# Final combine of the routed expert rows: both gathers and the residual summed in one SBUF buffer by DMA, with the last normalisation split across engines and its store cut in two

A Trainium2 kernel in raw Bass, reviewed for correctness before it was run.

## The reference

~~~python
import numpy as np
import jax
import jax.numpy as jnp
def _softmax(x, axis=-1):
    return jax.nn.softmax(x, axis=axis)
def _gelu(x):
    return jax.nn.gelu(x, approximate=True)
def _silu(x):
    return jax.nn.silu(x)
def _sigmoid(x):
    return jax.nn.sigmoid(x)
def _layernorm(x, axis=-1, eps=1e-05):
    m = jnp.mean(x, axis=axis, keepdims=True)
    v = jnp.var(x, axis=axis, keepdims=True)
    return (x - m) / jnp.sqrt(v + eps)
def _scatter_add(tgt, idx, src, axis=0):
    return tgt.at[idx].add(src)
def _segment_sum(src, seg, n):
    return jax.ops.segment_sum(src, seg, n)
kernel_name = 'mk_seq_postln_d1_jaxref_r4_cd425a'
def setup_inputs(seed: int=0):
    np.random.seed(seed)
    _w = jnp.asarray
    def _L0_attn_setup():
        import jax, jax.numpy as jnp
        import numpy as np
        D_MODEL = 256
        N_LAYERS = 2
        D_STATE = 64
        D_CONV = 4
        EXPAND = 2
        D_INNER = EXPAND * D_MODEL
        HEADDIM = D_STATE
        NHEADS = D_INNER // HEADDIM
        CONV_DIM = D_INNER + 2 * D_STATE
        D_IN_PROJ = 2 * D_INNER + 2 * D_STATE + NHEADS
        EPS = 1e-05
        def _layernorm(x, w, b):
            m = x.mean(-1, keepdims=True)
            v = ((x - m) ** 2).mean(-1, keepdims=True)
            return (x - m) * jax.lax.rsqrt(v + EPS) * w + b
        def _mamba2(u, in_w, conv_w, conv_b, dt_bias, A_log, Dp, rms_w, out_w):
            b, l, _ = u.shape
            zxbcdt = u @ in_w.T
            z, xBC, dt = jnp.split(zxbcdt, [D_INNER, D_INNER + CONV_DIM], axis=-1)
            dt = jax.nn.softplus(dt + dt_bias)
            xBC = jnp.transpose(xBC, (0, 2, 1))
            xBC = jax.lax.conv_general_dilated(xBC, conv_w[:, None, :], (1,), [(D_CONV - 1, 0)], dimension_numbers=('NCH', 'OIH', 'NCH'), feature_group_count=CONV_DIM)
            xBC = jnp.transpose(xBC, (0, 2, 1)) + conv_b
            xBC = jax.nn.silu(xBC)
            xh, Bm, Cm = jnp.split(xBC, [D_INNER, D_INNER + D_STATE], axis=-1)
            xh = xh.reshape(b, l, NHEADS, HEADDIM)
            A = -jnp.exp(A_log)
            dA = jnp.exp(dt * A)
            def step(state, inputs):
                dA_t, dt_t, x_t, B_t, C_t = inputs
                state = dA_t[:, :, None, None] * state + (dt_t[:, :, None] * x_t)[..., None] * B_t[:, None, None, :]
                y_t = jnp.einsum('bhpn,bn->bhp', state, C_t)
                return (state, y_t)
            xs = (jnp.moveaxis(dA, 1, 0), jnp.moveaxis(dt, 1, 0), jnp.moveaxis(xh, 1, 0), jnp.moveaxis(Bm, 1, 0), jnp.moveaxis(Cm, 1, 0))
            init = jnp.zeros((b, NHEADS, HEADDIM, D_STATE), u.dtype)
            _, ys = jax.lax.scan(step, init, xs)
            y = jnp.moveaxis(ys, 0, 1) + Dp[None, None, :, None] * xh
            y = y.reshape(b, l, D_INNER)
            y = y * jax.nn.silu(z)
            y = y * jax.lax.rsqrt(jnp.mean(y * y, -1, keepdims=True) + EPS) * rms_w
            return y @ out_w.T
        key = jax.random.key(seed)
        ks = jax.random.split(key, 8)
        B, L = (2, 1024)
        return {'x': jax.random.normal(ks[0], (B, L, D_MODEL), jnp.float32), 'ln_w': jnp.ones((N_LAYERS, D_MODEL), jnp.float32), 'ln_b': jnp.zeros((N_LAYERS, D_MODEL), jnp.float32), 'in_proj_w': jax.random.normal(ks[1], (N_LAYERS, D_IN_PROJ, D_MODEL), jnp.float32) * D_MODEL ** (-0.5), 'conv_w': jax.random.normal(ks[2], (N_LAYERS, CONV_DIM, D_CONV), jnp.float32) * D_CONV ** (-0.5), 'conv_b': jnp.zeros((N_LAYERS, CONV_DIM), jnp.float32), 'dt_bias': jax.random.normal(ks[3], (N_LAYERS, NHEADS), jnp.float32) * 0.5, 'A_log': jnp.log(jax.random.uniform(ks[4], (N_LAYERS, NHEADS), jnp.float32, 1.0, 16.0)), 'D': jnp.ones((N_LAYERS, NHEADS), jnp.float32), 'rms_w': jnp.ones((N_LAYERS, D_INNER), jnp.float32), 'out_proj_w': jax.random.normal(ks[5], (N_LAYERS, D_MODEL, D_INNER), jnp.float32) * D_INNER ** (-0.5)}
    _L0_attn_in = _L0_attn_setup()
    def _L0_ffn_setup():
        import jax, jax.numpy as jnp
        import numpy as np
        D_MODEL = 256
        NUM_EXPERTS = 8
        TOP_K = 2
        B, S = (1, 512)
        key = jax.random.key(seed)
        ks = jax.random.split(key, 8)
        sd = 1.0 / np.sqrt(D_MODEL)
        x = jax.random.normal(ks[0], (B, S, D_MODEL), dtype=jnp.float32)
        gate_w = jax.random.normal(ks[1], (D_MODEL, NUM_EXPERTS), dtype=jnp.float32) * sd
        gate_b = jnp.zeros((NUM_EXPERTS,), dtype=jnp.float32)
        w1 = jax.random.normal(ks[2], (NUM_EXPERTS, D_MODEL, 8 * D_MODEL), dtype=jnp.float32) * sd
        b1 = jnp.zeros((NUM_EXPERTS, 8 * D_MODEL), dtype=jnp.float32)
        w2 = jax.random.normal(ks[3], (NUM_EXPERTS, 4 * D_MODEL, D_MODEL), dtype=jnp.float32) * (1.0 / np.sqrt(4 * D_MODEL))
        b2 = jnp.zeros((NUM_EXPERTS, D_MODEL), dtype=jnp.float32)
        return {'x': x, 'gate_w': gate_w, 'gate_b': gate_b, 'w1': w1, 'b1': b1, 'w2': w2, 'b2': b2}
    _L0_ffn_in = _L0_ffn_setup()
    _d = {'L0_attn_x': _L0_attn_in['x'], 'L0_attn_ln_w': _L0_attn_in['ln_w'], 'L0_attn_ln_b': _L0_attn_in['ln_b'], 'L0_attn_in_proj_w': _L0_attn_in['in_proj_w'], 'L0_attn_conv_w': _L0_attn_in['conv_w'], 'L0_attn_conv_b': _L0_attn_in['conv_b'], 'L0_attn_dt_bias': _L0_attn_in['dt_bias'], 'L0_attn_A_log': _L0_attn_in['A_log'], 'L0_attn_D': _L0_attn_in['D'], 'L0_attn_rms_w': _L0_attn_in['rms_w'], 'L0_attn_out_proj_w': _L0_attn_in['out_proj_w'], 'L0_ffn_gate_w': _L0_ffn_in['gate_w'], 'L0_ffn_gate_b': _L0_ffn_in['gate_b'], 'L0_ffn_w1': _L0_ffn_in['w1'], 'L0_ffn_b1': _L0_ffn_in['b1'], 'L0_ffn_w2': _L0_ffn_in['w2'], 'L0_ffn_b2': _L0_ffn_in['b2']}
    _x0 = _d['L0_attn_x']
    _d['L0_attn_x'] = jax.random.normal(jax.random.fold_in(jax.random.key(seed), 1), (8, 512, 256), dtype=_x0.dtype)
    del _x0
    return _d
def reference(L0_attn_x, L0_attn_ln_w, L0_attn_ln_b, L0_attn_in_proj_w, L0_attn_conv_w, L0_attn_conv_b, L0_attn_dt_bias, L0_attn_A_log, L0_attn_D, L0_attn_rms_w, L0_attn_out_proj_w, L0_ffn_gate_w, L0_ffn_gate_b, L0_ffn_w1, L0_ffn_b1, L0_ffn_w2, L0_ffn_b2):
    def _L0_attn_ref(x, ln_w, ln_b, in_proj_w, conv_w, conv_b, dt_bias, A_log, D, rms_w, out_proj_w):
        import jax, jax.numpy as jnp
        import numpy as np
        D_MODEL = 256
        N_LAYERS = 2
        D_STATE = 64
        D_CONV = 4
        EXPAND = 2
        D_INNER = EXPAND * D_MODEL
        HEADDIM = D_STATE
        NHEADS = D_INNER // HEADDIM
        CONV_DIM = D_INNER + 2 * D_STATE
        D_IN_PROJ = 2 * D_INNER + 2 * D_STATE + NHEADS
        EPS = 1e-05
        def _layernorm(x, w, b):
            m = x.mean(-1, keepdims=True)
            v = ((x - m) ** 2).mean(-1, keepdims=True)
            return (x - m) * jax.lax.rsqrt(v + EPS) * w + b
        def _mamba2(u, in_w, conv_w, conv_b, dt_bias, A_log, Dp, rms_w, out_w):
            b, l, _ = u.shape
            zxbcdt = u @ in_w.T
            z, xBC, dt = jnp.split(zxbcdt, [D_INNER, D_INNER + CONV_DIM], axis=-1)
            dt = jax.nn.softplus(dt + dt_bias)
            xBC = jnp.transpose(xBC, (0, 2, 1))
            xBC = jax.lax.conv_general_dilated(xBC, conv_w[:, None, :], (1,), [(D_CONV - 1, 0)], dimension_numbers=('NCH', 'OIH', 'NCH'), feature_group_count=CONV_DIM)
            xBC = jnp.transpose(xBC, (0, 2, 1)) + conv_b
            xBC = jax.nn.silu(xBC)
            xh, Bm, Cm = jnp.split(xBC, [D_INNER, D_INNER + D_STATE], axis=-1)
            xh = xh.reshape(b, l, NHEADS, HEADDIM)
            A = -jnp.exp(A_log)
            dA = jnp.exp(dt * A)
            def step(state, inputs):
                dA_t, dt_t, x_t, B_t, C_t = inputs
                state = dA_t[:, :, None, None] * state + (dt_t[:, :, None] * x_t)[..., None] * B_t[:, None, None, :]
                y_t = jnp.einsum('bhpn,bn->bhp', state, C_t)
                return (state, y_t)
            xs = (jnp.moveaxis(dA, 1, 0), jnp.moveaxis(dt, 1, 0), jnp.moveaxis(xh, 1, 0), jnp.moveaxis(Bm, 1, 0), jnp.moveaxis(Cm, 1, 0))
            init = jnp.zeros((b, NHEADS, HEADDIM, D_STATE), u.dtype)
            _, ys = jax.lax.scan(step, init, xs)
            y = jnp.moveaxis(ys, 0, 1) + Dp[None, None, :, None] * xh
            y = y.reshape(b, l, D_INNER)
            y = y * jax.nn.silu(z)
            y = y * jax.lax.rsqrt(jnp.mean(y * y, -1, keepdims=True) + EPS) * rms_w
            return y @ out_w.T
        h = x
        for i in range(N_LAYERS):
            res = h
            h = _layernorm(h, ln_w[i], ln_b[i])
            h = _mamba2(h, in_proj_w[i], conv_w[i], conv_b[i], dt_bias[i], A_log[i], D[i], rms_w[i], out_proj_w[i])
            h = h + res
        return h
    def _L0_ffn_ref(x, gate_w, gate_b, w1, b1, w2, b2):
        import jax, jax.numpy as jnp
        import numpy as np
        D_MODEL = 256
        NUM_EXPERTS = 8
        TOP_K = 2
        B, S = (1, 512)
        gate_logits = jnp.einsum('bsd,de->bse', x, gate_w) + gate_b
        weights, indices = jax.lax.top_k(gate_logits, TOP_K)
        weights = jax.nn.softmax(weights, axis=-1)
        h = jnp.einsum('bsd,edh->ebsh', x, w1) + b1[:, None, None, :]
        xh, gh = jnp.split(h, 2, axis=-1)
        act = jax.nn.silu(gh) * xh
        out_e = jnp.einsum('ebsf,efd->ebsd', act, w2) + b2[:, None, None, :]
        out_e = jnp.transpose(out_e, (1, 2, 0, 3))
        sel = jnp.take_along_axis(out_e, indices[..., None], axis=2)
        return jnp.sum(sel * weights[..., None], axis=2)
    x = L0_attn_x
    x = _layernorm(x + _L0_attn_ref(x, L0_attn_ln_w, L0_attn_ln_b, L0_attn_in_proj_w, L0_attn_conv_w, L0_attn_conv_b, L0_attn_dt_bias, L0_attn_A_log, L0_attn_D, L0_attn_rms_w, L0_attn_out_proj_w), axis=-1)
    x = _layernorm(x + _L0_ffn_ref(x, L0_ffn_gate_w, L0_ffn_gate_b, L0_ffn_w1, L0_ffn_b1, L0_ffn_w2, L0_ffn_b2), axis=-1)
    return x
_drawn_inputs = setup_inputs
def setup_inputs(seed=0):
    import zlib
    import numpy as np
    out = dict(_drawn_inputs(seed))
    spreads = {'L0_attn_ln_w': (1.0, 0.2),
     'L0_attn_ln_b': (0.0, 0.1),
     'L0_attn_conv_b': (0.0, 0.1),
     'L0_attn_D': (1.0, 0.2),
     'L0_attn_rms_w': (1.0, 0.2),
     'L0_ffn_gate_b': (0.0, 0.1),
     'L0_ffn_b1': (0.0, 0.1),
     'L0_ffn_b2': (0.0, 0.1)}
    factors = {}
    for name, (base, spread) in spreads.items():
        noise = np.random.default_rng([zlib.crc32(name.encode()), seed]).standard_normal(out[name].shape)
        drawn = base * np.exp(spread * noise) if base else spread * noise
        out[name] = jnp.asarray(drawn.astype(out[name].dtype))
    for name, factor in factors.items():
        out[name] = (out[name] * factor).astype(out[name].dtype)
    return out
~~~

## The kernel before

This version passed the check below.

Parts that the change does not touch are left out, as marked.

~~~python
from contextlib import ExitStack
import concourse.bass as bass
from concourse import mybir
F32 = mybir.dt.float32
F16 = mybir.dt.float16
I32 = mybir.dt.int32
U32 = mybir.dt.uint32
ALU = mybir.AluOpType
ACT = mybir.ActivationFunctionType
AX = mybir.AxisListType
P = 128
NB, T, D = 8, 512, 256
NK = T // P
KD = D // P
NH, HD, DS = 8, 64, 64
DI = NH * HD
NCT = DI // P
NC = NCT + 1
TAPS = 4
DPROJ = 2 * DI + 2 * DS + NH
OX, OBC, ODT = DI, 2 * DI, 2 * DI + 2 * DS
EPS = 1e-5
NE, FF = 8, 1024
NF = FF // P
NTOK = NB * T
NTILE = NTOK // P
W1N, W2N = KD * 2 * FF, NF * D
WEX = W1N + W2N
S1, S2 = 16.0, 32.0
SG = 2.0
PASSES = ((0, 0), (0, 1), (1, 0))
QROWS = NTOK + P
DUMMY = NE * QROWS
QW = D + 3
W_OTHER, W_MORE, E_MIN = D, D + 1, D + 2
WB = 3
NJ = (2 * NTOK) // P + NE - 1
NRUN = NJ
NJ += -NJ % WB
NJT = NJ + WB
NGRP = NRUN // WB
NLEFT = NRUN - NGRP * WB
assert NLEFT == WB - 1
LG = NK
CLEAR_STEPS = 10
CLEAR = (NJ - NTILE) // CLEAR_STEPS
assert CLEAR * CLEAR_STEPS == NJ - NTILE
PLAIN = ["dt", "c4", "c0", "c1", "c2", "c3", "z0", "z1", "z2", "ln0", "ln1", "z3"]
WITH3 = ["dt", "c4", "c0", "c1", "c2", "c3", "t0", "t1", "z0", "lg", "z1", "z2", "rk", "ln0", "ln1", "z3"]
FIRST = ["ln0", "ln1"] + PLAIN[:-3] + ["ln0n", "ln1n", "z3"]
ONLY3 = ["t0", "t1", "lg", "rk"]
LAST_HB = 109
USES = {"a0": -1, "a1": 1, "o0": 2, "a2": 3, "o1": 4, "a3": 5, "o2": 6, "o3": 8}
CONV_ORDER = ["c4", "c0", "c1", "c2", "c3"]
MAMBA_UNITS = 2 * NB
NCOUNT_Z = 2 * (NK - 1)
def at_least(eng, sem, count):
    if isinstance(count, int) and count <= 0:
        return
    eng.wait_ge(sem, count)
class Chain:
    def __init__(self, eng, sem, per, unit):
        self.eng, self.sem, self.base, self.per, self.n = eng, sem, per * unit, per, 0
# ... lines 64 to 69 left out
def quarter(n):
    a, b = n * WEX // 4, (n + 1) * WEX // 4
    cuts = [a, W1N, b] if a < W1N < b else [a, b]
    return [(u, v, S1 if v <= W1N else S2) for u, v in zip(cuts, cuts[1:])]
class Step:
    def __init__(self, u, half, layer, parity, fills, half_base, first=False, last=False, s3=False):
        self.u, self.h, self.layer, self.q = u, half, layer, parity
        self.fills, self.hb = fills, half_base
        self.first, self.last, self.s3 = first, last, s3
        self.epilogue = isinstance(u, int) and u >= MAMBA_UNITS
        self.next_layer = 1 if (layer == 1 or (isinstance(u, int) and u == NB - 1)) else 0
    def fill(self, name):
        p = self.fills.index(name)
        return p % 2, self.hb + p // 2
class Chunk:
    def __init__(self, st, k):
        ahead = 1 if k == NK else 0
        self.k, self.u = k % NK, st.u + ahead
        self.q = (st.q + ahead) % 2
        self.kq, self.n = k % 2, NK * self.u + self.k
        self.layer = st.next_layer if ahead else st.layer
        self.u6, self.st = (NCOUNT_Z * self.u), st
    def use(self, kind):
# ... lines 93 to 98 left out
        return 8 * self.u + off
def schedule(eng, prologue, first, plain, routed, final, epilogue):
    prologue(Step(-1, -1, 0, 1, FIRST, 0))
    first(Step(0, 0, 0, 0, PLAIN, 7, first=True))
    with eng.Fori(0, 3) as i:
        for r in range(2):
# ... lines 105 to 114 left out
def build(nc, x, w_in, conv_w, conv_b, ln_w, ln_b, dt_bias, a_log, d_skip, rms_w, w_out,
          gate_w, gate_b, w_exp, b1, b2, out):
    h1 = nc.dram_tensor("h1", [NB, T, D], F32, kind="Internal").ap()
    hx = nc.dram_tensor("hx", [NB, T, D], F32, kind="Internal").ap()
    x1_rows = nc.dram_tensor("x1_rows", [NTOK, D], F32, kind="Internal").ap()
    queue = nc.dram_tensor("queue", [DUMMY + 4 * P, QW], F32, kind="Internal").ap()
    step_rows = nc.dram_tensor("step_rows", [2, NK * NH, P], F32, kind="Internal").ap()
    answer = nc.dram_tensor("answer", [NJ * P, D], F32, kind="Internal").ap()
    ctx = ExitStack()
    with ctx:
        def sb(name, shape, dt=F32):
            return ctx.enter_context(nc.sbuf_tensor(name, shape, dt))
        def sem(name):
            return ctx.enter_context(nc.semaphore(name))
# ... lines 129 to 146 left out
        ARENA = 50400
        arena = sb("arena", [P, ARENA])
        def carver():
            at = [0]
            def carve(*shape, dt=F32, peek=False):
# ... lines 152 to 164 left out
                elif len(shape) == 3:
                    ap = ap.rearrange("p (a b c) -> p a b c", a=shape[0], b=shape[1])
                elif len(shape) == 4:
                    ap = ap.rearrange("p (a b c d) -> p a b c d", a=shape[0], b=shape[1], c=shape[2])
                return ap
            return carve
        carve = carver()
# ... lines 172 to 226 left out
        cnt, moved = carve(NE), carve(NE - 1)
        behind, shift = carve(NTILE, NE - 1), carve(NTILE)
        rows_u = carve(NTILE, 2)
        nt, end = carve(NE), carve(NE)
        tcmp = carve(NE, NTILE)
        j128 = carve(NTILE)
        cmp_, cmp_nt = carve(NJT, NE), carve(NJT, NE)
        ej, stj, usedj, tmpj = carve(NJT), carve(NJT), carve(NJT), carve(NJT)
        plan_f = carve(3 * NJT + 2 * NE + WB)
        plan_i = carve(3 * NJT + 2 * NE + WB, dt=I32)
        fst, fmv = carve(NB, LG, 6), carve(NB, LG, 2)
        fve, fsd, frs, fnb = carve(NB, LG), carve(NB, LG), carve(NB, LG), carve(NB, LG)
        total = carve(NTILE, D)
        rows_lh = carve(2, NTILE)
        slot_lh = carve(2, NTILE, dt=U32)
        n7, t7, need_f = carve(NB), carve(NB), carve(NB * WB)
        need_i = carve(NB * WB, dt=I32)
        cmp7, cmpj = carve(NB, NTILE), carve(NB, NJ)
        high = carve(NTILE, D)
        pa = [ctx.enter_context(nc.psum_tensor(f"pa{i}", [P, T], F32)) for i in range(2)]
        pe_ = [ctx.enter_context(nc.psum_tensor(f"pe{i}", [P, T], F32)) for i in range(2)]
        pt = ctx.enter_context(nc.psum_tensor("pt", [P, T], F32))
        pm = ctx.enter_context(nc.psum_tensor("pm", [P, T], F32))
        py = ctx.enter_context(nc.psum_tensor("py", [P, T], F32))
        pz = ctx.enter_context(nc.psum_tensor("pz", [P, T], F32))
        CBT, IDENT4 = pe_[0][:, 0:P], pe_[1]
        def scratch(first, *shape):
            n = 1
            for s in shape:
                n *= s
            ap = pe_[0][:, P + first:P + first + n]
            return ap.rearrange("p (a b) -> p a b", a=shape[0]) if len(shape) == 2 else ap
        TOP_F, BEST = scratch(0, NK, 2), scratch(8, NK)
        E_GT, SIGN = scratch(12, NK), scratch(16, NK)
        MORE, SLOT = scratch(20, NK), scratch(24, NK, 2)
        POS = scratch(32, NK, NE)
        CS, STEP, BTR = pm[:, 0:3 * NK * NH], pm[0:NK * NH, P:2 * P], pm[:, 0:NK * DS]
        OUT = pm[:, T - D:T]
# ... lines 265 to 321 left out
        xh_ready, x_done = sem("xh_ready"), sem("x_done")
        high0 = sem("high0")
        bias_ready = sem("bias_ready")
        glu_done = [sem("glu_done0"), sem("glu_done1")]
        hi_done = [sem("hi_done0"), sem("hi_done1")]
        high_w = sem("high_w")
        uf_ready, ul_ready = sem("uf_ready"), sem("ul_ready")
        gh_ready = sem("gh_ready")
        late_w = sem("late_w")
        xq_in = [sem(f"xq_in{i}") for i in range(WB)]
        f_t_full, f_t_free = sem("f_t_full"), sem("f_t_free")
        f_full = [sem(f"f_full{i}") for i in range(4)]
        silu_done = [sem("silu_done0"), sem("silu_done1")]
        act_done = sem("act_done")
        o_full, o_ready = sem("o_full"), sem("o_ready")
        ans_out = [sem(f"ans_out{i}") for i in range(WB)]
        c_plan = sem("c_plan")
        need_ready = sem("need_ready")
        x1_back = sem("x1_back")
        f_sum = sem("f_sum")
        got = [sem(f"got{b}") for b in range(NB)]
        f_var, f_rs, f_out = sem("f_var"), sem("f_rs"), sem("f_out")
        w_half, w_ready, b_ready = sem("w_half"), sem("w_ready"), sem("b_ready")
        f_scale = sem("f_scale")
        cleared = sem("cleared")
        slots_ready = sem("slots_ready")
        low_got = sem("low_got")
        out_done = sem("out_done")
        c_fin = sem("c_fin")
        N_PARAMS = 12
        N_CONSTS = 1
        GATE, VALUE, GLU = [pe_[0], pe_[1]], [pa[0], pa[1]], [pm, pz]
        def rows(dram, b):
            return dram[b].rearrange("(k p) d -> p k d", p=P)
        def over_p(ap, k=None):
            return ap.unsqueeze(2).to_broadcast([ap.shape[0], NH, HD])
        block = ctx.enter_context(nc.Block())
        @block.sync
        def _(sp):
            def turned(v):
                if v == 0:
                    return 1, 1
                return 0, 1 + 6 * v if v <= 10 else 69 + 8 * (v - 11)
            def load_hln(w):
                q = w % 2
# ... lines 367 to 369 left out
                if w < NB:
                    sp.dma_start(hln[:, q], rows(x, w)).then_inc(hln_in[q], 16)
                else:
                    b = min(w - NB, NB - 1)
                    sp.wait_ge(stored[b % 2], 16 * (b // 2 + 1) + 16)
                    sp.dma_start(hln[:, q], rows(h1, b)).then_inc(hln_in[q], 16)
            load_hln(0)
            n_params = [0]
            def param(dst, src):
                sp.dma_start(dst, src).then_inc(params, 16)
                n_params[0] += 1
            for dst, src in ((lnw, ln_w), (lnb, ln_b)):
                param(dst[:, 0:NB], src[:, 0:1].to_broadcast([P, NB, KD]))
                param(dst[:, NB:2 * NB + 1], src[:, 1:2].to_broadcast([P, NB + 1, KD]))
            param(dtb, dt_bias.unsqueeze(0).to_broadcast([P, 2, NH]))
            param(aneg, a_log.unsqueeze(0).to_broadcast([P, 2, NH]))
# ... lines 386 to 398 left out
            for s in range(2):
                row = DUMMY + (2 + s) * P
                sp.dma_start(queue[row:row + P, :], zeros[:, :]).then_inc(stored[s], 16)
            def store_steps(v):
                sp.wait_ge(ex_ready, v + 1)
# ... lines 404 to 413 left out
            for u in range(MAMBA_UNITS + 1):
                q = u % 2
                if u < MAMBA_UNITS:
                    at_least(sp, h_ready, u - 1)
                    if u >= 2:
                        sp.wait_ge(hx_out[q], 16 * (min(u - 2, NB - 2 + q) // 2 + 1))
                    sp.dma_start(hres[:, q], rows(x, u) if u < NB else rows(hx, u - NB)).then_inc(hres_in[q], 16)
                if 1 <= u <= NB:
                    sp.wait_ge(h_ready, u)
# ... lines 423 to 429 left out
                if 2 <= u < 2 + CLEAR_STEPS:
                    a, b = NTILE + (u - 2) * CLEAR, NTILE + (u - 1) * CLEAR
                    sp.dma_start(answer[a * P:b * P, :].rearrange("(j p) d -> p j d", p=P),
                                 zeros[:, 0:D].unsqueeze(1).to_broadcast([P, CLEAR, D])).then_inc(cleared, 16)
                if u > NB:
                    b = u - 1 - NB
                    sp.wait_ge(x1_ready, b + 1)
                    sp.dma_start(x1_rows[b * T:(b + 1) * T, :].rearrange("(k p) d -> p k d", p=P),
                                 x1b[:, 1 - q, :, 0:D]).then_inc(stored[1 - q], 16)
                if u + 3 <= MAMBA_UNITS:
# ... lines 440 to 444 left out
            for e in range(NE):
                end_e = sp.value_load(plan_i[0:1, 3 * NJT + e:3 * NJT + e + 1], min_val=0, max_val=NTOK)
                sp.dma_start(queue[bass.ds(end_e + e * QROWS, P), :], zeros[:, :]).then_inc(padded, 16)
            sp.wait_ge(padded, 16 * NE)
            for s in range(2):
                sp.wait_ge(scattered[s], 16 * 2 * NK * (NB // 2) + 16)
                sp.wait_ge(stored[s], 16 * NB + 16)
            def load_rows(i, r):
                row = sp.value_load(plan_i[0:1, bass.ds(WB * i + r, 1)], min_val=0, max_val=DUMMY + (WB - 1) * P)
                sp.dma_start(xq[:, r % WB], queue[bass.ds(row, P), :]).then_inc(xq_in[r % WB], 16)
            sp.wait_ge(cleared, 16 * CLEAR_STEPS)
            for r in range(WB):
                load_rows(0, r)
            sp.dma_start(b1a, b1).then_inc(bias_in, 16)
            sp.dma_start(b2a, b2.unsqueeze(0).to_broadcast([P, NE, D])).then_inc(bias_in, 16)
            def swap_rows(i, r):
                sp.wait_ge(w_ready, WB * i + (r + 1))
                sp.sem_inc(hop, 1)
                load_rows(i + 1, r)
                sp.wait_ge(o_ready, WB * i + (r + 2))
                sp.sem_inc(hop, 1)
                sp.dma_start(answer[bass.ds((WB * i + r) * P, P), :], yt[:, r]).then_inc(ans_out[r], 16)
            with sp.Fori(0, NGRP) as i:
                for r in range(WB):
                    swap_rows(i, r)
            for r in range(NLEFT):
                swap_rows(NGRP, r)
            for b in range(NB):
                sp.wait_ge(f_out, b + 1)
                sp.dma_start(out[b * T:(b + 1) * T, :].rearrange("(k p) d -> p k d", p=P),
                             total[:, b * NK:(b + 1) * NK]).then_inc(out_done, 16)
            sp.wait_ge(out_done, 16 * NB)
        @block.tensor
        def _(pe):
            def fill(st, name, product):
                bank, before = st.fill(name)
                at_least(pe, a_free[bank], before)
                product(pa[bank]).then_inc(a_full[bank], 1)
            def s1_fill(st, name):
                l, vq = st.next_layer, 1 - st.q
                v = st.u + 1
                passes = [(d, ab) for d in range(KD) for ab in PASSES]
                if name[:2] == "ln":
                    d, ahead = int(name[2]), not (st.u == -1 and len(name) == 3) if isinstance(st.u, int) else True
                    w, wq = (st.u + 2, st.q) if ahead else (0, 0)
                    if d == 0:
                        pe.wait_ge(ln_done, w + 1)
                    def go(bank):
                        for k in range(NK):
                            ins = pe.transpose(bank[:, k * P:(k + 1) * P], hln[:, wq, k, d * P:(d + 1) * P], ident[:, :])
# ... lines 495 to 507 left out
                elif name[0] == "c":
                    c = int(name[1])
                    def go(bank):
# ... lines 511 to 513 left out
                        return ins
                else:
                    k = int(name[1])
                    def go(bank):
# ... lines 518 to 522 left out
            def s3_fill(st, name):
# ... lines 524 to 532 left out
                elif name == "lg":
# ... lines 534 to 536 left out
                    def go(bank):
# ... lines 538 to 541 left out
                        return ins
                else:
                    pe.wait_ge(oh_ready, st.u - NB)
                    def go(bank):
# ... lines 546 to 551 left out
            def do_fills(st, names):
                for n in names:
                    if n in ONLY3:
                        s3_fill(st, n)
                    else:
                        s1_fill(st, n)
            def chunk_a(c):
# ... lines 559 to 634 left out
            def prologue(st):
# ... lines 636 to 652 left out
                do_fills(st, ["z3"])
            def first(st):
                c = [Chunk(st, k) for k in range(NK + 1)]
                chunk_a(c[1])
# ... lines 657 to 821 left out
            schedule(pe, prologue, first, plain, routed, final, epilogue)
            def part(p, hl, first, n):
                return w_split[:, bass.ds(p, 1), hl, first:first + n].rearrange("p a b -> p (a b)")
            def experts(i):
# ... lines 826 to 895 left out
        def _(act_e):
# ... lines 897 to 1008 left out
            def prologue(st):
# ... lines 1010 to 1032 left out
                z_silu(st, 3)
            def first(st):
                c = [Chunk(st, k) for k in range(NK + 1)]
                chunk_a(c[1])
# ... lines 1037 to 1203 left out
            high_in(0)
            schedule(e, prologue, first, plain, routed, final, epilogue)
            def rows_out(i, r):
                e.wait_ge(f_t_full, WB * i + (r + 1))
                e.activation(xh[:, r % WB].rearrange("p d t -> p (d t)"), pt[:, 0:KD * P], ACT.Copy).then_inc(xh_ready, 1)
            def gate(i, r, half, ex_):
# ... lines 1210 to 1213 left out
                for f in range(4):
                    ff = NF + 4 * half + f
                    ins = e.activation(sg[:, half, f, :], GATE[half][:, f * P:(f + 1) * P], ACT.Silu,
                                       bias=b1a[:, bass.ds(ex_, 1), ff], scale=1.0 / S1)
                ins.then_inc(silu_done[half], 1)
            def high_part(i, r, half):
# ... lines 1220 to 1222 left out
            def tile(i, r):
                ex_ = e.value_load(plan_i[0:1, bass.ds(WB * i + (r + NJT), 1)], min_val=0, max_val=NE - 1)
                rows_out(i, r + 1)
                gate(i, r, 0, ex_)
# ... lines 1227 to 1230 left out
                e.sem_inc(hop, 1)
                e.activation(b_row[:, r], b2a[:, bass.ds(ex_, 1), :].rearrange("p o d -> p (o d)"), ACT.Copy,
                             scale=w_row[:, r:r + 1]).then_inc(b_ready, 1)
            e.wait_ge(plan_done, 1)
            rows_out(0, 0)
            e.wait_ge(bias_ready, 1)
            for r in range(WB):
                tile(0, r)
            with e.Fori(1, NGRP) as i:
                for r in range(WB):
                    tile(i, r)
            for r in range(NLEFT):
                tile(NGRP, r)
            def root(b):
                e.wait_ge(f_var, b + 1)
                e.activation(fsd[:, b], fve[:, b], ACT.Sqrt).then_inc(f_rs, 1)
            def normalise(b):
                e.wait_ge(f_scale, b + 1)
                for k in range(LG):
                    row = total[:, b * LG + k]
                    ins = e.activation(row, row, ACT.Identity, scale=frs[:, b, k:k + 1], bias=fnb[:, b, k:k + 1])
                ins.then_inc(f_out, 1)
            root(0)
            for b in range(1, NB):
                root(b)
                normalise(b - 1)
            normalise(NB - 1)
        @block.vector
        def _(dve):
            def ln_stats(w, hw, wq):
                ch = Chain(dve, c_dve1, 2, w)
                dve.wait_ge(hln_in[wq], 16 * (hw + 1))
                for k in range(NK):
                    ins = dve.bn_stats(st6[:, k, :], hln[:, wq, k, :])
                ch.link(ins)
                dve.sem_inc(hop, 1)
                for k in range(NK):
# ... lines 1268 to 1270 left out
                at_least(dve, ln_rs, w)
                dve.tensor_scalar(nm, mv[:, :, 0], -1.0, None, ALU.mult)
                dve.tensor_scalar(ve, mv[:, :, 1], EPS, None, ALU.add).then_inc(ln_var, 1)
            def wait_fill(st, name):
                bank, before = st.fill(name)
# ... lines 1276 to 1309 left out
            def end_b(st):
                wq = 1 - st.q
                dve.wait_ge(srs_ready, st.u)
                dve.wait_ge(out_free, NK * st.u)
                dve.wait_ge(hres_in[wq], 16 * ((st.h + 1) if wq == 0 else st.h))
                for k in range(NK):
                    ins = dve.scalar_tensor_tensor(ob[:, wq, k, :], ob[:, wq, k, :], srs[:, k:k + 1],
                                                   hres[:, wq, k, :], ALU.mult, ALU.add)
                ins.then_inc(h_ready, 1)
            def end_add(st):
                wq = 1 - st.q
                dve.wait_ge(h_scaled, st.u - NB)
                dve.wait_ge(hres_in[wq], 16 * ((st.h + 1) if wq == 0 else st.h))
                dve.tensor_tensor(ob[:, wq], ob[:, wq], hres[:, wq], ALU.add).then_inc(h_ready, 1)
            def weigh(st):
# ... lines 1325 to 1366 left out
            def s3_stats(st):
# ... lines 1368 to 1378 left out
                dve.tensor_scalar(rnm, rmv[:, :, 0], -1.0, None, ALU.mult)
                dve.tensor_scalar(rve, rmv[:, :, 1], EPS, None, ALU.add).then_inc(r_var, 1)
                return ch
            def s3_top(st, ch):
# ... lines 1383 to 1406 left out
            def s3_place(st, ch):
# ... lines 1408 to 1417 left out
                dve.tensor_tensor(POS[:, 1:NK, :], rank[:, 1:NK, :], base[:, 0:NK - 1, :], ALU.add)
                dve.tensor_tensor(base[:, NK - 1, :], base[:, NK - 2, :], total[:, NK - 1, :], ALU.add).then_inc(a_free[bank], 1)
                dve.tensor_copy(x1b[:, wq, :, W_MORE], MORE)
                dve.wait_ge(a_free[bank], before + 1)
# ... lines 1422 to 1435 left out
            def prologue(st):
# ... lines 1437 to 1449 left out
                chunk_mix(Chunk(st, NK))
            def first(st):
                c = [Chunk(st, k) for k in range(NK + 1)]
                ln_stats(st.u + 2, st.h + 1, st.q)
# ... lines 1454 to 1599 left out
            S1_LINKS = 1 + NC * (TAPS - 2)
            def low_in(l, done):
                dve.wait_ge(high_w, 2 * l + 1)
                ins = dve.scalar_tensor_tensor(win[:, l, 1], win_raw[:, l], S1, win[:, l, 0], ALU.mult, ALU.subtract)
                if done is not None:
                    ins.then_inc(done, 1)
            def low_out(l, done):
                dve.wait_ge(high_w, 2 * l + 2)
                dve.tensor_tensor(wout[:, l, 1], wout_raw[l], wout[:, l, 0], ALU.subtract).then_inc(done, 1)
            def low_weights(l, done):
                low_in(l, None)
                low_out(l, done)
# ... lines 1612 to 1620 left out
            dve.tensor_scalar(cw, cw, 1.0 / S1, None, ALU.mult)
            dve.tensor_scalar(rmsw, rmsw, S2 / SG, None, ALU.mult).then_inc(c_prep, 1)
            dve.wait_ge(c_prep, 2)
            dve.tensor_scalar(aneg, aneg, -1.0, None, ALU.mult)
# ... lines 1625 to 1629 left out
            def step(ins):
                at[0] += 1
                ins.then_inc(c_plan, 1)
                dve.wait_ge(c_plan, at[0])
            def cells(ap, n=NJT):
                return ap.unsqueeze(2).to_broadcast([1, n, NE])
            jr, jd = jrow[0:1, :], jdum[0:1, :]
# ... lines 1637 to 1657 left out
            NG = NJT // WB
# ... lines 1659 to 1687 left out
            step(dve.tensor_tensor(rows_lh[:, 1], row1, row2, ALU.max))
            dve.tensor_copy(slot_lh, rows_lh).then_inc(slots_ready, 1)
            step(dve.tensor_scalar(n7[0:1], last_count[0:1, :], qbase[0:1, NE - 1:NE], None, ALU.subtract))
            step(dve.tensor_tensor(cmp7[0:1], n7[0:1].unsqueeze(2).to_broadcast([1, NB, NTILE]),
# ... lines 1692 to 1706 left out
            def weigh_rows(i, r):
                j, b = WB * i + r, r % WB
                dve.wait_ge(xq_in[b], 16 * (i + (r // WB + 1)))
                dve.sem_inc(hop, 1)
                dve.scalar_tensor_tensor(w_eq[:, b:b + 1], xq[:, b, E_MIN:E_MIN + 1], e_tab[:, bass.ds(j, 1)],
                                         xq[:, b, W_MORE:W_MORE + 1], ALU.is_equal, ALU.mult).then_inc(w_half, 1)
                dve.wait_ge(w_half, j + 1)
                dve.tensor_tensor(w_row[:, b:b + 1], w_eq[:, b:b + 1], xq[:, b, W_OTHER:W_OTHER + 1],
                                  ALU.add).then_inc(w_ready, 1)
            def gated(i, r, half, ex_):
# ... lines 1717 to 1720 left out
                for f in range(4):
                    ff = 4 * half + f
                    ins = dve.scalar_tensor_tensor(GLU[half][:, f * P:(f + 1) * P], VALUE[half][:, f * P:(f + 1) * P],
                                                   b1v[:, bass.ds(ex_, 1), ff], sg[:, half, f, :],
                                                   ALU.add, ALU.mult)
                ins.then_inc(glu_done[half], 1)
# ... lines 1727 to 1731 left out
            def tile(i, r):
                rows_low(i, r + 1)
                ex_ = dve.value_load(plan_i[0:1, bass.ds(WB * i + (r + NJT), 1)], min_val=0, max_val=NE - 1)
                for half in range(2):
                    gated(i, r, half, ex_)
                    if half == 0:
                        weigh_rows(i, r + 1)
                    low_part(i, r, half)
            def result(i, r, first):
                b = r % WB
                dve.wait_ge(b_ready, WB * i + (r + 1))
                dve.wait_ge(o_full, WB * i + (r + 1))
                if not first:
                    dve.wait_ge(ans_out[b], 16 * i)
                dve.sem_inc(hop, 1)
# ... lines 1747 to 1750 left out
            dve.wait_ge(bias_in, 32)
            dve.tensor_scalar(b2a, b2a, S1 * S2, None, ALU.mult)
            dve.tensor_scalar(b1v, b1a[:, :, 0:NF], S1, None, ALU.mult).then_inc(bias_ready, 1)
            dve.wait_ge(bias_ready, 1)
            for r in range(WB):
# ... lines 1756 to 1759 left out
            result(0, WB - 1, True)
            for r in range(1, WB):
                tile(1, r)
                result(1, r - 1, False)
            with dve.Fori(2, NGRP) as i:
                for r in range(WB):
                    tile(i, r)
                    result(i - 1 if r == 0 else i, (r - 1) % WB, False)
            for r in range(NLEFT):
                tile(NGRP, r)
                result(NGRP - 1 if r == 0 else NGRP, (r - 1) % WB, False)
            result(NGRP, NLEFT - 1, False)
            fin_steps = [0]
            def fin_step(ins):
                fin_steps[0] += 1
                ins.then_inc(c_fin, 1)
                dve.wait_ge(c_fin, fin_steps[0])
            def spread_of(b):
                if b == 0:
                    dve.wait_ge(x1_back, 16 * NB)
                dve.wait_ge(got[b], 16 * LG)
                rows_b = total[:, b * LG:(b + 1) * LG, :]
                dve.tensor_tensor(rows_b, rows_b, high[:, b * LG:(b + 1) * LG, :], ALU.add).then_inc(f_sum, 1)
                dve.wait_ge(f_sum, b + 1)
                for k in range(LG):
                    ins = dve.bn_stats(fst[:, b, k], total[:, b * LG + k])
                fin_step(ins)
                for k in range(LG):
                    ins = dve.bn_aggr(fmv[:, b, k], fst[:, b, k])
                fin_step(ins)
                dve.tensor_scalar(fve[:, b], fmv[:, b, :, 1], EPS, None, ALU.add).then_inc(f_var, 1)
            def scale_of(b):
                dve.wait_ge(f_rs, b + 1)
                fin_step(dve.reciprocal(frs[:, b], fsd[:, b]))
                dve.scalar_tensor_tensor(fnb[:, b], fmv[:, b, :, 0], -1.0, frs[:, b], ALU.mult, ALU.mult
                                         ).then_inc(f_scale, 1)
            spread_of(0)
            for b in range(1, NB):
                spread_of(b)
                scale_of(b - 1)
            scale_of(NB - 1)
        @block.gpsimd
        def _(pool):
            own = [0]
            def next_(ins):
                own[0] += 1
                ins.then_inc(c_pool, 1)
                pool.wait_ge(c_pool, own[0])
            next_(pool.memset(zeros[:, :], 0.0))
            for s in range(2):
                row = DUMMY + s * P
                pool.dma_start(queue[row:row + P, :], zeros[:, :]).then_inc(scattered[s], 16)
            pool.memset(step_t[0:NK * NH, :, 0:1], 0.0)
            next_(pool.memset(ones[:, :], 1.0))
            pool.memset(half_neg[:, :], -0.5)
            pool.iota(sign_i[:, :], [[0, NE // 2], [-2, 2]], base=1, channel_multiplier=0)
            pool.iota(jrow_i[:, :], [[1, NJT]], base=0, channel_multiplier=0)
            next_(pool.iota(jdum_i[:, :], [[0, NJT // WB], [P, WB]], base=DUMMY, channel_multiplier=0))
            pool.tensor_copy(sign[:, :], sign_i[:, :])
            pool.tensor_copy(jrow[:, :], jrow_i[:, :])
# ... lines 1820 to 1831 left out
            pool.sem_inc(consts, 1)
            def by_head(ap):
                return ap.unsqueeze(2).to_broadcast([ap.shape[0], NH, HD])
            def load_weights(e):
                for n in range(4):
# ... lines 1837 to 1844 left out
            def split(e):
                p = e % 2
                for n in range(4):
                    for a, b, scale in quarter(n):
                        raw, high, low = w_raw[:, a:b], w_split[:, p, 0, a:b], w_split[:, p, 1, a:b]
                        pool.tensor_scalar(high, raw, scale, 0.0, ALU.mult, ALU.add)
                        next_(pool.tensor_scalar(raw, raw, scale, 0.0, ALU.mult, ALU.add))
                        ins = pool.tensor_tensor(low, raw, high, ALU.subtract)
                next_(ins)
                pool.sem_inc(w_have, 1)
            def link(ins, done, before):
                ins.then_inc(done, 1)
                pool.wait_ge(done, before + 1)
            def u_low(w, wq, st, name):
                (bank, before), d = st.fill(name), int(name[2])
# ... lines 1860 to 1876 left out
            def rsqrt_x1(st):
# ... lines 1878 to 1880 left out
                pool.tensor_tensor(rnb, rnm, rrs, ALU.mult).then_inc(r_rs, 1)
            def scatter(m, mq, first, end_):
                if first == 0:
                    pool.wait_ge(slot_ready, m + 1)
                    pool.sem_inc(hop, 1)
                for n in range(first, end_):
                    pool.indirect_dma_start(queue, bass.IndirectOffsetOnAxis(ap=slot[:, mq, n:n + 1], axis=0),
                                            x1b[:, mq, n % NK, :], None).then_inc(scattered[mq], 16)
            def scatter_before(st, first, end_):
                if st.s3 and not (isinstance(st.u, int) and st.u == NB + 1):
                    scatter(st.u - NB - 2, st.q, first, end_)
# ... lines 1892 to 1925 left out
            def prologue(st):
# ... lines 1927 to 1933 left out
                x_d(Chunk(st, NK))
            def first(st):
                c = [Chunk(st, k) for k in range(NK + 1)]
                gated(c[0])
# ... lines 1938 to 2078 left out
                scatter(NB - 1, 1, 0, 2 * NK)
            rsqrt_ln(0)
            schedule(pool, prologue, first, plain, routed, final, epilogue)
            for e in range(1, NE):
                if e == 1:
                    pool.wait_ge(plan_done, 1)
                    for s in range(2):
                        pool.wait_ge(scattered[s], 16 * 2 * NK * (NB // 2) + 16)
                        pool.wait_ge(stored[s], 16 * NB + 16)
                    for b in range(WB):
                        pool.wait_ge(xq_in[b], 16)
                load_weights(e)
                if e >= 2:
                    end_e = pool.value_load(plan_i[0:1, 3 * NJT + NE + e - 2:3 * NJT + NE + e - 1], min_val=0, max_val=NJ)
                    pool.wait_ge(o_ready, end_e + 1)
                    pool.sem_inc(hop, 1)
                pool.wait_ge(w_raw_in, 64 * (e + 1))
                split(e)
            def get_rows(dst, t, which, done):
                pool.indirect_dma_start(dst[:, t, :], None, answer,
                                        bass.IndirectOffsetOnAxis(ap=slot_lh[:, which, t:t + 1], axis=0)
                                        ).then_inc(done, 16)
            def wait_tiles(s, tiles):
                pool.wait_ge(ans_out[s], 16 * tiles)
                pool.sem_inc(hop, 1)
            pool.wait_ge(slots_ready, 1)
            for s in range(WB):
                at = 3 * NJT + 2 * NE + s
                wait_tiles(s, pool.value_load(plan_i[0:1, at:at + 1], min_val=1, max_val=NJ // WB))
            for t in range(NTILE):
                get_rows(total, t, 0, low_got)
            pool.wait_ge(need_ready, 1)
            for b in range(NB):
                for s in range(WB):
                    wait_tiles(s, pool.value_load(need_i[0:1, b * WB + s:b * WB + s + 1], min_val=1, max_val=NJ // WB))
                if b == 0:
                    pool.wait_ge(low_got, 16 * NTILE)
                    for n in range(NB):
                        pool.dma_start(total[:, n * NK:(n + 1) * NK], x1_rows[n * T:(n + 1) * T, :].rearrange(
                            "(k p) d -> p k d", p=P), accum_op=ALU.add).then_inc(x1_back, 16)
                for k in range(LG):
                    get_rows(high, b * LG + k, 1, got[b])
def kernel(**inputs):
    import numpy as _np
    import concourse.bacc as _bacc
    from concourse import mybir as _mybir
    from concourse.bass_utils import run_bass_kernel_spmd as _run
    def get(name):
        return _np.asarray(inputs["L0_" + name])
    def columns(a, tiles):
        a = a.reshape((a.shape[0], tiles, P) + a.shape[2:])
        return _np.moveaxis(a, 2, 0)
    def by_partition(a, tiles):
        return a.reshape(NE, tiles, P, -1).transpose(0, 2, 1, 3).reshape(NE, P, -1)
    laid = {
        "x": get("attn_x"),
        "w_in": get("attn_in_proj_w").transpose(0, 2, 1),
        "conv_w": columns(get("attn_conv_w"), NC),
        "conv_b": columns(get("attn_conv_b"), NC),
        "ln_w": columns(get("attn_ln_w"), KD),
# ... lines 2139 to 2145 left out
        "gate_b": get("ffn_gate_b"),
        "w_exp": _np.concatenate([by_partition(get("ffn_w1"), KD), by_partition(get("ffn_w2"), NF)], axis=2),
        "b1": get("ffn_b1").reshape(NE, 2 * NF, P).transpose(2, 0, 1),
        "b2": get("ffn_b2"),
# ... lines 2150 to 2152 left out
    for name, a in laid.items():
        a = _np.ascontiguousarray(a)
        arrays[f"in_{name}"] = a
        args.append(nc.dram_tensor(f"in_{name}", a.shape, _mybir.dt.from_np(a.dtype), kind="ExternalInput").ap())
    args.append(nc.dram_tensor("out_0", (NTOK, D), F32, kind="ExternalOutput").ap())
# ... lines 2158 to 2161 left out
~~~

## The change

The tail of the kernel adds each token's two weighted expert rows to its x1 row, then applies the closing layer norm. The new version gathers the earlier expert row into `total`, adds x1 by an accumulating DMA, and adds the later expert row by an accumulating indirect gather. This drops the `high` buffer and the VectorE add. The semaphores become per batch, so x1 can be added while the experts still run. The last batch's normalisation is shared by ScalarE and VectorE, and its store is cut in two so that the tail is shorter.

~~~diff
--- before.py
+++ after.py
@@ -41,8 +41,9 @@
 NGRP = NRUN // WB
 NLEFT = NRUN - NGRP * WB
 assert NLEFT == WB - 1
 LG = NK
+HALF = LG // 2
 CLEAR_STEPS = 10
 CLEAR = (NJ - NTILE) // CLEAR_STEPS
 assert CLEAR * CLEAR_STEPS == NJ - NTILE
 PLAIN = ["dt", "c4", "c0", "c1", "c2", "c3", "z0", "z1", "z2", "ln0", "ln1", "z3"]
@@ -241,9 +242,8 @@
         slot_lh = carve(2, NTILE, dt=U32)
         n7, t7, need_f = carve(NB), carve(NB), carve(NB * WB)
         need_i = carve(NB * WB, dt=I32)
         cmp7, cmpj = carve(NB, NTILE), carve(NB, NJ)
-        high = carve(NTILE, D)
         pa = [ctx.enter_context(nc.psum_tensor(f"pa{i}", [P, T], F32)) for i in range(2)]
         pe_ = [ctx.enter_context(nc.psum_tensor(f"pe{i}", [P, T], F32)) for i in range(2)]
         pt = ctx.enter_context(nc.psum_tensor("pt", [P, T], F32))
         pm = ctx.enter_context(nc.psum_tensor("pm", [P, T], F32))
@@ -336,17 +336,17 @@
         o_full, o_ready = sem("o_full"), sem("o_ready")
         ans_out = [sem(f"ans_out{i}") for i in range(WB)]
         c_plan = sem("c_plan")
         need_ready = sem("need_ready")
-        x1_back = sem("x1_back")
-        f_sum = sem("f_sum")
+        x1_back = [sem(f"x1_back{b}") for b in range(NB)]
         got = [sem(f"got{b}") for b in range(NB)]
         f_var, f_rs, f_out = sem("f_var"), sem("f_rs"), sem("f_out")
         w_half, w_ready, b_ready = sem("w_half"), sem("w_ready"), sem("b_ready")
         f_scale = sem("f_scale")
         cleared = sem("cleared")
         slots_ready = sem("slots_ready")
-        low_got = sem("low_got")
+        low_got = [sem(f"low_got{b}") for b in range(NB)]
+        f_half = sem("f_half")
         out_done = sem("out_done")
         c_fin = sem("c_fin")
         N_PARAMS = 12
         N_CONSTS = 1
@@ -468,13 +468,19 @@
                 for r in range(WB):
                     swap_rows(i, r)
             for r in range(NLEFT):
                 swap_rows(NGRP, r)
-            for b in range(NB):
+            def rows_away(first, end_):
+                sp.dma_start(out[first * P:end_ * P, :].rearrange("(k p) d -> p k d", p=P),
+                             total[:, first:end_]).then_inc(out_done, 16)
+            for b in range(NB - 1):
                 sp.wait_ge(f_out, b + 1)
-                sp.dma_start(out[b * T:(b + 1) * T, :].rearrange("(k p) d -> p k d", p=P),
-                             total[:, b * NK:(b + 1) * NK]).then_inc(out_done, 16)
-            sp.wait_ge(out_done, 16 * NB)
+                rows_away(b * NK, (b + 1) * NK)
+            sp.wait_ge(f_half, 1)
+            rows_away(NTILE - HALF, NTILE)
+            sp.wait_ge(f_out, NB)
+            rows_away(NTILE - LG, NTILE - HALF)
+            sp.wait_ge(out_done, 16 * (NB + 1))
         @block.tensor
         def _(pe):
             def fill(st, name, product):
                 bank, before = st.fill(name)
@@ -1245,9 +1251,9 @@
                 e.wait_ge(f_var, b + 1)
                 e.activation(fsd[:, b], fve[:, b], ACT.Sqrt).then_inc(f_rs, 1)
             def normalise(b):
                 e.wait_ge(f_scale, b + 1)
-                for k in range(LG):
+                for k in range(LG if b < NB - 1 else LG - HALF):
                     row = total[:, b * LG + k]
                     ins = e.activation(row, row, ACT.Identity, scale=frs[:, b, k:k + 1], bias=fnb[:, b, k:k + 1])
                 ins.then_inc(f_out, 1)
             root(0)
@@ -1774,14 +1780,9 @@
                 fin_steps[0] += 1
                 ins.then_inc(c_fin, 1)
                 dve.wait_ge(c_fin, fin_steps[0])
             def spread_of(b):
-                if b == 0:
-                    dve.wait_ge(x1_back, 16 * NB)
                 dve.wait_ge(got[b], 16 * LG)
-                rows_b = total[:, b * LG:(b + 1) * LG, :]
-                dve.tensor_tensor(rows_b, rows_b, high[:, b * LG:(b + 1) * LG, :], ALU.add).then_inc(f_sum, 1)
-                dve.wait_ge(f_sum, b + 1)
                 for k in range(LG):
                     ins = dve.bn_stats(fst[:, b, k], total[:, b * LG + k])
                 fin_step(ins)
                 for k in range(LG):
@@ -1797,8 +1798,13 @@
             for b in range(1, NB):
                 spread_of(b)
                 scale_of(b - 1)
             scale_of(NB - 1)
+            dve.wait_ge(f_scale, NB)
+            for k in range(LG - HALF, LG):
+                row = total[:, NTILE - LG + k]
+                ins = dve.tensor_scalar(row, row, frs[:, NB - 1, k:k + 1], fnb[:, NB - 1, k:k + 1], ALU.mult, ALU.add)
+            ins.then_inc(f_half, 1)
         @block.gpsimd
         def _(pool):
             own = [0]
             def next_(ins):
@@ -2093,32 +2099,40 @@
                     pool.wait_ge(o_ready, end_e + 1)
                     pool.sem_inc(hop, 1)
                 pool.wait_ge(w_raw_in, 64 * (e + 1))
                 split(e)
-            def get_rows(dst, t, which, done):
-                pool.indirect_dma_start(dst[:, t, :], None, answer,
-                                        bass.IndirectOffsetOnAxis(ap=slot_lh[:, which, t:t + 1], axis=0)
-                                        ).then_inc(done, 16)
+            def get_low(b):
+                for t in range(b * LG, (b + 1) * LG):
+                    pool.indirect_dma_start(total[:, t, :], None, answer,
+                                            bass.IndirectOffsetOnAxis(ap=slot_lh[:, 0, t:t + 1], axis=0)
+                                            ).then_inc(low_got[b], 16)
+            def add_x1(b):
+                pool.wait_ge(low_got[b], 16 * LG)
+                pool.dma_start(total[:, b * NK:(b + 1) * NK], x1_rows[b * T:(b + 1) * T, :].rearrange(
+                    "(k p) d -> p k d", p=P), accum_op=ALU.add).then_inc(x1_back[b], 16)
+            def add_high(b):
+                pool.wait_ge(x1_back[b], 16)
+                for t in range(b * LG, (b + 1) * LG):
+                    pool.indirect_dma_start(total[:, t, :], None, answer,
+                                            bass.IndirectOffsetOnAxis(ap=slot_lh[:, 1, t:t + 1], axis=0),
+                                            compute_op=ALU.add).then_inc(got[b], 16)
             def wait_tiles(s, tiles):
                 pool.wait_ge(ans_out[s], 16 * tiles)
                 pool.sem_inc(hop, 1)
             pool.wait_ge(slots_ready, 1)
             for s in range(WB):
                 at = 3 * NJT + 2 * NE + s
                 wait_tiles(s, pool.value_load(plan_i[0:1, at:at + 1], min_val=1, max_val=NJ // WB))
-            for t in range(NTILE):
-                get_rows(total, t, 0, low_got)
+            get_low(0)
+            for b in range(1, NB):
+                get_low(b)
+                add_x1(b - 1)
+            add_x1(NB - 1)
             pool.wait_ge(need_ready, 1)
             for b in range(NB):
                 for s in range(WB):
                     wait_tiles(s, pool.value_load(need_i[0:1, b * WB + s:b * WB + s + 1], min_val=1, max_val=NJ // WB))
-                if b == 0:
-                    pool.wait_ge(low_got, 16 * NTILE)
-                    for n in range(NB):
-                        pool.dma_start(total[:, n * NK:(n + 1) * NK], x1_rows[n * T:(n + 1) * T, :].rearrange(
-                            "(k p) d -> p k d", p=P), accum_op=ALU.add).then_inc(x1_back, 16)
-                for k in range(LG):
-                    get_rows(high, b * LG + k, 1, got[b])
+                add_high(b)
 def kernel(**inputs):
     import numpy as _np
     import concourse.bacc as _bacc
     from concourse import mybir as _mybir
~~~

## The check

The check is the build for the chip, then a run in the instruction-level simulator with its race detector on. The run must end, and the outputs must be finite and agree with the reference within bounds. The ways it can end:

A. it passes
B. a data race: two accesses to the same memory (SBUF, PSUM or DRAM) that nothing orders, a PSUM bank conflict among them
C. a semaphore race: a wait that different increments can meet, or an increment or clear that is not ordered with a wait and can change what the wait sees
D. deadlock or hang: instructions wait on each other for ever, whether the build finds the cycle, the simulator stops, or the run times out
E. NaN or inf turns up in an output or on the way
F. wrong values: finite, but they differ from the reference by more than the check allows
G. a read of memory that was never written or still holds another tile's data, or an access out of bounds
H. the build refuses the kernel: no space, an operand or instruction that the hardware rules do not allow, or a check of the builder such as low-precision accumulation
I. the chip stops the program with an error

## The review, before the run

**Three writers of `total`, per batch b (rows 4b to 4b+3).** `get_low(b)` issues four indirect gathers, each adding 16 to `low_got[b]`. `add_x1(b)` waits for `16 * LG` = 64, the full count, then adds x1 and gives `x1_back[b]` 16. `add_high(b)` waits for that 16, then issues four accumulating gathers, each adding 16 to `got[b]`. VectorE waits for 64. The Trainium skill's DMA page says an accumulate must wait for any earlier DMA on the same bytes, and each of the two accumulates does. The four gathers of a batch write distinct rows. Every wait is for the whole of what its semaphore can receive, so no partial completion can meet one.

**Coverage.** `get_low(0)` comes first. The loop then does `get_low(b)` and `add_x1(b - 1)` for b = 1..7, and `add_x1(NB - 1)` closes. Each batch gets exactly one low pass, one x1 add and one high pass.

**x1_rows read earlier than before.** The x1 add now precedes `need_ready`. Pool has already passed `pool.wait_ge(stored[s], 16 * NB + 16)` at e == 1. Each parity of `stored` receives one zero store, four h1 stores and four x1 stores, which is 9 × 16 = 144. All of x1_rows has therefore landed.

**answer reads.** The low gathers still follow the `plan_i` tile waits, and the high gathers of batch b still follow the three `need_i` waits. Both guards are unchanged.

**Arena.** The low gathers start writing `total` at the same point as before, so any aliasing with earlier phases is as it was. `high` was the last visible carve of the arena, so removing it moves none of the buffers shown. The other visible uses of the name, as in `split`, are locals.

**Deadlock.** Pool now blocks on `low_got` before `need_ready`, and on `x1_back` after it. Both depend only on DMAs that Pool has already issued. No other engine waits on Pool here except through `got`.

**VectorE and ScalarE on the last batch.** ScalarE handles k = 0, 1 (rows 28, 29). VectorE handles k = 2, 3 as `total[:, NTILE - LG + k]` (rows 30, 31). These are disjoint. VectorE waits `f_scale` ≥ 8 for its own `fnb`, and `frs` was waited through `fin_step`. The `bn_stats` reads of these rows finished under `c_fin`. ScalarE sees the DMA sums through `got`, VectorE, then `f_var` and `f_scale`. Removing `f_sum` is right because the add it guarded is gone.

**Stores.** Seven whole batches plus two halves make 9 × 16 = 144, which matches `16 * (NB + 1)`. `f_half` guards rows 30 and 31, and `f_out` ≥ 8 guards 28 and 29. `first * P` equals `b * T` for whole batches.

**Shapes and numerics.** `frs[:, NB - 1, k:k + 1]` and `fnb[...]` are [128, 1] fp32 pointer scalars of one dtype, and mult then add matches `Identity` with scale and bias. The three-term fp32 sum keeps its order, low + x1 and then high. Every row is filled by a plain gather before anything accumulates on it.

**Semaphore budget.** Three are removed and 17 added, a net gain of 14. The part shown of the kernel before declares roughly 54, and the hidden declarations add to that, against the 256 on the core, of which some are reserved.

**Least trust.** This goes to `compute_op=ALU.add` on an indirect gather into SBUF. The old code accumulated only with a direct `dma_start(..., accum_op=...)`. The DMA page ties accumulate to the GpSimd path, which is used here, and speaks of indirect accumulates and of SBUF destinations. Its explicit indirect example is a scatter, though, so a builder refusal or an ignored operator cannot be excluded from the code alone. An ignored operator would overwrite low + x1 and give wrong values.

Chances: A 0.82, B 0.04, C 0.02, D 0.01, E 0.01, F 0.03, G 0.01, H 0.05, I 0.01.

Forecast: A.

## The result

The version passed the check. It also gave the right result on a Trainium2 chip.

## Why

The riskiest change is that `total` now has three DMA writers per batch, two of which read the destination before writing it. The Trainium skill's DMA page (DMA: Bandwidth & Descriptors) says nothing holds the bytes between an accumulate's read and its write, and that queue order is no substitute for a completion wait. Here each stage waits for the whole of the stage before:

- `get_low(b)` issues four plain gathers. `add_x1(b)` begins with `pool.wait_ge(low_got[b], 16 * LG)`, which is 64, all that `low_got[b]` can receive.
- `add_high(b)` begins with `pool.wait_ge(x1_back[b], 16)`, the whole increment of the one x1 add.
- VectorE reads the rows only after `dve.wait_ge(got[b], 16 * LG)`. The high gathers are issued after the x1 wait, and that one after the low wait, so 64 on `got[b]` covers all three writers. That is why VectorE could drop its own wait on `x1_back`.

The per-batch semaphores carry weight. In the new loop `get_low(b)` is issued before `add_x1(b - 1)`, so two batches of gathers can be in flight together. One shared `low_got` with a rising threshold could be met by the later batch's increments while an earlier gather was still landing. The x1 add could then be lost under that gather's write. This variant was not run.

The indirect gather with `compute_op=ALU.add` was the open question on legality. The build accepted it. The values agreed with the reference, in the simulator and on the chip, so the operator was applied. An ignored one would have replaced low + x1 with the later expert row alone.

The x1 add also moved ahead of `need_ready`. It reads `x1_rows`, and Pool has already passed `pool.wait_ge(stored[s], 16 * NB + 16)`, 144 per parity, in the expert loop. The accesses to `answer` keep their old guards: the `plan_i` waits before the low gathers, and the three `need_i` waits before each `add_high(b)`.

In the last batch two engines write `total`. ScalarE runs `range(LG if b < NB - 1 else LG - HALF)`, so k = 0 and 1, rows 28 and 29. VectorE runs `range(LG - HALF, LG)`, rows 30 and 31. The line `dve.wait_ge(f_scale, NB)` matters although VectorE itself wrote `fnb`. The skill's VectorE page reports that a [P,1] `tensor_reduce` statistic used as the next op's scalar operand without a semaphore is read stale. Leaving that wait out was not run.

The stores match their guards: `f_half` precedes the store of rows 30 and 31, and `f_out` at 8 precedes that of rows 28 and 29. Seven whole stores and two halves give 9 × 16 = 144, which is `16 * (NB + 1)`. Leaving the old `16 * NB` would have let SP finish with a store still in flight.

The new waits close no cycle. Pool's new waits are on DMAs it issued earlier in its own order. `f_half` and the last `f_out` both follow VectorE's final `f_scale`, which waits on nothing SP does in its output stores.

The pass does not settle which of these orderings the run would have exposed if missing, since no run with a part left out is shown. It also does not give the margin of the numeric comparison or the time gained.

## On a chip

The DMA page says a write that lands between an accumulate's read and write is lost. Here the code's full-count waits close that gap, and the Trainium2 run gave the right result. How many chip runs were made is not shown.

## The review in hindsight

The forecast of A was right. The deciding step was the chain of writers on `total`: "Every wait is for the whole of what its semaphore can receive, so no partial completion can meet one." Together with "each of the two accumulates does", it closed the lost-update risk, which is the main way this change could go wrong.

The 5% left for a builder refusal and 3% for wrong values rested at least in part on the indirect gather with `compute_op=ALU.add`. That was a fair doubt: the printed part of the earlier version accumulated only with a direct DMA, and the code alone could not answer it. The build and the values did.

One point was thin. The review noted that VectorE waits on `f_scale` for "its own `fnb`" without saying why a same-engine wait is needed there. It also listed the per-batch semaphores as safe without saying that the interleaving of `get_low(b)` before `add_x1(b - 1)` is what would make one shared count with a rising threshold unsafe.

## What to carry to other kernels

When a sum moves from a compute engine into accumulating DMAs, list every writer of each destination row and check that each accumulate is issued only after the full completion count of the writer before it. When DMAs of several batches are in flight together, check that each batch has its own semaphore, or that a shared one is waited for only at the total of all their increments, since later increments can fill an earlier count. When a tail is split between engines or stores, recount the row ranges and the final wait, and look for a wait even where an engine uses its own fresh [P,1] result as a scalar.
